# A change to a kernel

A Trainium2 kernel in raw Bass. Each change is traced through the code before it is run; then its result is given, and at the end why.

## The inputs

From the reference program:

~~~python
kernel_name = 'mk_lm_tower_d1_tok_ids512_r4_48e948'
~~~

The reference program's inputs, by name, type and shape:

~~~text
x: int32 [16, 512]
L0_tok_emb_table: float32 [16, 89]
L0_tok_proj_w: float32 [528, 39]
L0_tok_proj_b: float32 [39]
L0_attn_W_qkv: float32 [128, 384]
L0_attn_b_qkv: float32 [384]
L0_attn_W_out: float32 [128, 128]
L0_attn_b_out: float32 [128]
L0_ffn_router_w: float32 [128, 8]
L0_ffn_router_b: float32 [8]
L0_ffn_Wi: float32 [8, 128, 512]
L0_ffn_Wh: float32 [8, 128, 512]
L0_ffn_b: float32 [8, 512]
L0_ffn_Wo: float32 [8, 128, 128]
L0_ffn_bo: float32 [8, 128]
~~~

## The kernel

This version passes the check below. Parts that the changes do not touch are left out, as marked.

~~~python
import concourse.bass as bass
from concourse import mybir
from contextlib import ExitStack
def lm_tower_kernel(nc, x_ids, frame_ids, emb_table, proj_w, proj_b, w_qkv, b_qkv, w_out, b_out,
# ... lines 5 to 10 stand in the diff
    P = 128
    STEPS, SEQ = x_ids.shape
    VOCAB, D_EMB = 16, 89
    D = w_out.shape[0]
    D_ENC = D - D_EMB
    NFFT, NFREQ = dft.shape[0], dft.shape[2]
# ... lines 17 to 23 left out
    KB = QB + 2 * PAD
    NBLK = TF // QB
    HB = NBLK // 2
    E = wi.shape[0]
    K = 2
    TILES = SEQ // P
    EPS = 1e-5
    W_SCALE, V_SCALE = 2.0 ** 6, 2.0 ** 8
    UNSCALE = 1.0 / (W_SCALE * V_SCALE)
    I, F, G, O = 0, 1, 2, 3
    ORDER = (I, G, F, O)
    HI, LO = 0, 1
    NG = 4
    Q_SCALE = 2.0 ** 4
    SP_AT = dict(ids=0, qbd=6, vz=8, rows=28)
    PE_AT = dict(emb=1, xT=3, qkv=4, summary=7, window=8, feature=14, values=18, proj=21, x2T=23,
                 logits=24, maskT=27, bias=29)
    ACT_AT = dict(h=1, xT=3, qkv=4, split=5, summary=9, window=11, pr_hi=15, feature=16, x2T=23,
                  choice=25, maskT=27)
    DVE_AT = dict(onehot=0, moments=1, xn=2, pw=5, q_lo=5, kv_lo=6, v_win=7, w_max=8, s_max=9, s_sub=10, w_sum=11,
# ... lines 44 to 49 stand in the diff
    with ctx:
        def sb(name, shape, dt=f32):
            return ctx.enter_context(nc.sbuf_tensor(name, shape, dt))
        def pb(name, shape, dt=f32):
            return ctx.enter_context(nc.psum_tensor(name, shape, dt))
        def sem(name):
# ... lines 56 to 72 stand in the diff
        stats = sb("stats", [P, TILES, 6])
        mv = sb("mv", [P, TILES, 2])
        veps = sb("veps", [P, TILES])
        spare = sb("spare", [P, 1])
        rstd = sb("rstd", [P, TILES])
        xn = sb("xn", [P, TILES, D])
        xnT = sb("xnT", [P, SEQ])
        qT = sb("qT", [P, SEQ])
        kw = sb("kw", [P, NW])
        kf = sb("kf", [P, TF + 2 * PAD])
# ... lines 83 to 88 stand in the diff
        red3 = sb("red3", [P, NW])
        oW = sb("oW", [P, NW])
        qbd = sb("qbd", [P, HEADS * TF])
        vz = sb("vz", [P, P * NBLK])
        vwin = sb("vwin", [P, NBLK * 32])
        pr = sb("pr", [P, NBLK * KB])
        prT = vwin
# ... lines 96 to 105 stand in the diff
        pair16 = lambda ap, n: ap.bitcast(f16).rearrange("p (n v) -> p n v", n=n, v=2)
        qp16, qbd16, vz16 = pair16(qperm, TF), pair16(qbd[:, :], HEADS * TF), pair16(vz[:, :], P * NBLK)
        vp = ew[:, 0:TF + 2 * PAD]
        vp16, pr16, prT16 = pair16(vp, TF + 2 * PAD), pair16(pr[:, :], NBLK * KB), pair16(prT[:, :], NBLK * KB)
        khl = xn[:, :, :].rearrange("p t d -> p (t d)").bitcast(f16)[:, 0:2 * (TF + 2 * PAD)] \
# ... lines 111 to 119 left out
        ident = sb("ident", [P, P])
# ... lines 121 to 123 left out
        bandb = sb("bandb", [P, KB], bf16)
        par_sb = sb("par_sb", [P, 2])
        m8_sb = sb("m8_sb", [P, E])
# ... lines 127 to 138 stand in the diff
        mag = vz[0:NFREQ, 0:VOCAB * NBJ]
        dft_sb = tmp[0:NFFT, 2, 0:2 * NFREQ]
# ... lines 141 to 155 stand in the diff
        s_const = sem("s_const")
        s_stft_in = sem("s_stft_in")
        s_zero = sem("s_zero")
        s_whi = sem("s_whi")
        s_wlo = sem("s_wlo")
        s_prep = sem("s_prep")
        s_oh64 = sem("s_oh64")
        s_dft_hi = sem("s_dft_hi")
        s_dft_lo = sem("s_dft_lo")
        s_dft = sem("s_dft")
        s_sq = sem("s_sq")
        s_msq = sem("s_msq")
        s_mag = sem("s_mag")
        s_encT = sem("s_encT")
        s_encT_sb = sem("s_encT_sb")
        s_enc = sem("s_enc")
        s_enc_sb = sem("s_enc_sb")
        s_enc_out = sem("s_enc_out")
        s_czero = sem("s_czero")
        s_mask_in = [sem("s_mask_in0"), sem("s_mask_in1")]
        s_xm = sem("s_xm")
        s_gate = sem("s_gate")
        s_tanh = sem("s_tanh")
        s_u = sem("s_u")
        s_v = sem("s_v")
        s_c = sem("s_c")
        s_tc = sem("s_tc")
# ... lines 183 to 206 stand in the diff
            (wqkv_sb[:, :], w_qkv), (bqkv_sb[:, :], b_qkv), (wout_sb[:, :], w_out),
            (rw_sb[:, :], router_w), (rb_sb[:, :], row(router_b).to_broadcast([P, E])), (bo_sb[:, :], bo),
            (bout_sb[:, :], row(b_out)), (ident[:, :], ident_dram), (hones[:, :], head_ones), (band_sb[:, :], band),
            (par_sb[:, :], parity), (m8_sb[:, :], expert_m8), (vcol[:, :], vocab_col),
            (bias_sb[:, :, :], b_lstm),
            (rows[0:ENC0 + NFR, :], frame_rows), (table[0:ENC0 + NFR, :], emb_table),
# ... lines 213 to 215 left out
        def _(sp):
            def load(dst, src, s):
                sp.dma_start(dst, src).then_inc(s, 16)
            load(fid, frame_ids, s_stft_in)
            load(dft_sb, dft.rearrange("n c f -> n (c f)"), s_stft_in)
            load(vrow, vocab_rows, s_stft_in)
            load(pw_sb.rearrange("f (v o) -> f v o", v=VOCAB), proj_w.rearrange("(f v) o -> f v o", v=VOCAB), s_stft_in)
            load(pbias, proj_b.rearrange("(n a) -> n a", a=1), s_stft_in)
            for dst, src in consts:
# ... lines 225 to 231 stand in the diff
            sp.wait_ge(s_enc_out, 32)
            def front(t, b):
                if t == SP_AT["ids"]:
                    sp_ids(b)
                if t == SP_AT["qbd"]:
                    sp.wait_ge(S["qlo"], b + 1)
                    if not is_zero(b):
                        sp.wait_ge(S["S"], b)
                    for h in range(HEADS):
                        load(qbd[DH * h:DH * h + DH, h * TF:(h + 1) * TF], qperm[DH * h:DH * h + DH, :], S["qbd"])
                if t == SP_AT["vz"]:
                    sp.wait_ge(S["vwin"], b + 1)
                    if not is_zero(b):
                        sp.wait_ge(S["O"], b)
                    for g in range(4):
                        load(vz[32 * g:32 * g + 32, g * KB * NBLK:(g + 1) * KB * NBLK], vwin[32 * g:32 * g + 32, :], S["vz"])
                if t == SP_AT["rows"]:
# ... lines 249 to 274 stand in the diff
            def step(s, par, first, last):
                for t in range(NG * E):
                    e, g = t // NG, t % NG
                    if t == 8 and not first:
                        store(s - 1, 1 - par)
                    if not last:
                        front(t, s + 1)
                    if g == 1 and e < E - 2:
# ... lines 283 to 293 stand in the diff
        def _(pe):
            mm = nc.tensor.matmul
            pe.wait_ge(s_stft_in, 80)
# ... lines 297 to 317 left out
            def front(t, b):
                b1 = b + 1
                if t == PE_AT["emb"]:
                    pe.wait_ge(S["onehot"], b1)
# ... lines 322 to 332 left out
                if t == PE_AT["qkv"]:
                    pe.wait_ge(S["xnT"], b1)
                    for j, dst, s in ((0, FA[:, 0, :], "qp"), (1, FA[:, 1, :], "kp"), (2, FB[:, :], "vp")):
                        mm(dst, wqkv_sb[:, j * D:(j + 1) * D], xnT[:, :], start=True, stop=True).then_inc(S[s], 1)
                if t == PE_AT["summary"]:
                    pe.wait_ge(S["pw"], b1)
                    pe.wait_ge(S["v"], b1)
                    mm(FB[:, :], hones[:, :], prod[:, :], start=True, stop=True).then_inc(S["sw"], 1)
# ... lines 341 to 354 left out
                if t == PE_AT["feature"]:
                    pe.wait_ge(S["pf"], b1)
                    mm(FB[:, 0:TF], hones[:, :], prod[:, 0:TF], start=True, stop=True).then_inc(S["sf"], 1)
                if t == PE_AT["values"]:
# ... lines 359 to 364 left out
                    last.then_inc(S["O"], 1)
# ... lines 366 to 382 left out
                if t == PE_AT["maskT"]:
                    pe.wait_ge(S["mwc"], b1)
# ... lines 385 to 387 left out
                    for i in range(TILES):
                        last = nc.tensor.transpose(FA[0:E, 1, i * P:(i + 1) * P], mw[:, i, :], ident[:, :])
                    last.then_inc(S["mwp"], 1)
                if t == PE_AT["bias"]:
                    pe.wait_ge(S["wT"], b1)
                    for i in range(TILES):
                        last = mm(FA[:, 0, i * D:(i + 1) * D], wT[:, i * P:(i + 1) * P], bo_sb[:, :], start=True, stop=True)
# ... lines 395 to 403 stand in the diff
                        pe.wait_ge(s_hlo, s * E + e - E + 1)
                parts = [(wi_sb, lambda k, v: xm[:, e % 2, k, v, :])]
                if not first:
                    parts.append((wh_sb, lambda k, v: Hs[:, e, v, k * SEQ:(k + 1) * SEQ]))
                seq = []
                for w, mov in parts:
# ... lines 410 to 437 stand in the diff
            pe.wait_ge(s_zero, 1)
# ... lines 439 to 449 stand in the diff
            act.wait_ge(s_stft_in, 80)
            A(dft16[:, HI, :], dft_sb, ACT.Copy, scale=V_SCALE).then_inc(s_dft_hi, 1)
            for c in range(NSC):
# ... lines 453 to 455 left out
                for r in range(2):
                    A(sq[:, r, :], gates[0:NFREQ, c % 2, r * SEQ:r * SEQ + SC], ACT.Square,
                      scale=1.0 / V_SCALE).then_inc(s_sq, 1)
            act.wait_ge(s_msq, NSC)
            A(mag, mag, ACT.Sqrt).then_inc(s_mag, 1)
            def front(t, b):
                b1 = b + 1
                if t == ACT_AT["h"]:
                    act.wait_ge(S["emb"], b1)
                    if not is_zero(b):
                        act.wait_ge(S["h2"], b)
                    A(h_sb[:, :, :].rearrange("p t d -> p (t d)"), FB[:, :], ACT.Copy).then_inc(S["hsb"], 1)
                if t == ACT_AT["xT"]:
                    act.wait_ge(S["xnTp"], b1)
                    A(xnT[:, :], FB[:, :], ACT.Copy).then_inc(S["xnT"], 1)
                if t == ACT_AT["qkv"]:
                    act.wait_ge(s_prep, 4)
                    act.wait_ge(S["qp"], b1)
                    if not is_zero(b):
                        act.wait_ge(S["S"], b)
                    A(qT[:, :], FA[:, 0, :], ACT.Identity, bias=bqkv_sb[:, 0:1], scale=DH ** -0.5).then_inc(S["q"], 1)
# ... lines 477 to 482 stand in the diff
                    A(kw[:, :], FA[:, 1, 0:NW], ACT.Identity, bias=bqkv_sb[:, 1:2])
                    A(kf[:, PAD:PAD + TF], FA[:, 1, NW:SEQ], ACT.Identity, bias=bqkv_sb[:, 1:2]).then_inc(S["k"], 1)
                    act.wait_ge(S["vp"], b1)
                    A(vw[:, :], FB[:, 0:NW], ACT.Identity, bias=bqkv_sb[:, 2:3])
# ... lines 487 to 493 stand in the diff
                    A(vp16[:, :, HI], vf[:, :], ACT.Copy, scale=Q_SCALE).then_inc(S["vhi"], 1)
                if t == ACT_AT["summary"]:
                    act.wait_ge(S["dw"], b1)
                    A(ew[:, :], prod[:, :], ACT.Exp).then_inc(S["ew"], 1)
                if t == ACT_AT["window"]:
                    act.wait_ge(S["dS"], b1)
                    A(pr[:, :], pr[:, :], ACT.Exp, scale=1.0 / (Q_SCALE * Q_SCALE)).then_inc(S["eS"], 1)
                if t == ACT_AT["pr_hi"]:
                    act.wait_ge(S["pn"], b1)
                    A(pr16[:, :, HI], vwin[:, :], ACT.Copy, scale=V_SCALE).then_inc(S["phi"], 1)
                if t == ACT_AT["feature"]:
                    act.wait_ge(S["df"], b1)
                    A(ew[:, 0:TF], prod[:, 0:TF], ACT.Exp).then_inc(S["ef"], 1)
                if t == ACT_AT["x2T"]:
                    act.wait_ge(S["x2p"], b1)
                    A(x32[:, :], FB[:, :], ACT.Copy).then_inc(S["x32"], 1)
                    A(xs[:, par_of(b), HI, :], FB[:, :], ACT.Copy, scale=V_SCALE).then_inc(S["xhi"], 1)
                if t == ACT_AT["choice"]:
                    act.wait_ge(S["dd"], b1)
                    A(m4[:, 6, :], m4[:, 5, :], ACT.Exp).then_inc(S["ed"], 1)
# ... lines 514 to 545 stand in the diff
                    if not last:
                        front(t, s + 1)
            par_of = lambda b: PAR[0]
            PAR = [0]
            def split_w_hi(src, dst, f, s_load):
                    act.wait_ge(s_load, 16)
                    v = src.rearrange("p a (b n) -> p (a b) n", b=2)
                    for c0, c1, half in ((0, 2, 0.5), (2, 3, 1.0), (3, 4, 0.5)):
                        A(dst[:, :, HI, c0 * P:c1 * P], v[:, :, c0 * P:c1 * P], ACT.Copy,
                          scale=W_SCALE * f * half).then_inc(s_whi, 1)
            split_w_hi(wi_st, wi_sb, 1.0, s_wi_load)
            act.wait_ge(s_encT, 1)
            A(encT, FA[0:D_ENC, 0, 0:NBJ], ACT.Identity, bias=pbias).then_inc(s_encT_sb, 1)
            act.wait_ge(s_enc, 1)
            A(encA, FA[:, 1, 0:D_ENC], ACT.Copy).then_inc(s_enc_sb, 1)
# ... lines 561 to 576 stand in the diff
            TT, TS, STT = V.tensor_tensor, V.tensor_scalar, V.scalar_tensor_tensor
            dve.wait_ge(s_stft_in, 80)
            NV = VOCAB // 3 + 1
            for v0 in range(0, VOCAB, NV):
                v1 = min(VOCAB, v0 + NV)
                TT(onehot64[:, v0 * NBJ:v1 * NBJ].rearrange("p (v n) -> p v n", n=NBJ),
                   fid.rearrange("p (a n) -> p a n", a=1).to_broadcast([NFFT, v1 - v0, NBJ]),
                   vrow[:, v0:v1].rearrange("p (v a) -> p v a", a=1).to_broadcast([NFFT, v1 - v0, NBJ]),
                   ALU.is_equal).then_inc(s_oh64, 1)
                if v0 == 0:
                    dve.wait_ge(s_dft_hi, 1)
                    STT(out=dft16[:, LO, :], in0=dft_sb, scalar=V_SCALE, in1=dft16[:, HI, :],
                        op0=ALU.mult, op1=ALU.subtract).then_inc(s_dft_lo, 1)
            V.memset(ones1[:, :], 1.0).then_inc(s_prep, 1)
            dve.wait_ge(s_const, 16 * len(consts))
            V.tensor_copy(identb[:, :], ident[:, :]).then_inc(s_prep, 1)
            V.tensor_copy(bandb[:, :], band_sb[:, :]).then_inc(s_prep, 1)
            TS(bqkv_sb[:, 0:1], bqkv_sb[:, 0:1], DH ** -0.5, None, ALU.mult)
            TS(bias_sb[:, :, I:F + 1], bias_sb[:, :, I:F + 1], 0.5, None, ALU.mult)
            TS(bias_sb[:, :, O:O + 1], bias_sb[:, :, O:O + 1], 0.5, None, ALU.mult).then_inc(s_prep, 1)
            for c in range(NSC):
                dve.wait_ge(s_sq, 2 * c + 2)
                TT(mag[:, c * SC:(c + 1) * SC], sq[:, 0, :], sq[:, 1, :], ALU.add).then_inc(s_msq, 1)
            def split_w_lo(a, b):
                parts = [(src.rearrange("p a (b n) -> p (a b) n", b=2)[:, :, c0 * P:c1 * P],
# ... lines 602 to 608 stand in the diff
                        op0=ALU.mult, op1=ALU.subtract).then_inc(s_wlo, 1)
            def wait(name, n):
                dve.wait_ge(S[name], n)
            def norm_stats(src, names):
                for i in range(TILES):
# ... lines 614 to 618 left out
            def bc(ap, n, c):
                return ap.rearrange("p (n a) -> p n a", a=1).to_broadcast([P, n, c])
            def front(t, b, q):
                b1 = b + 1
                if t == DVE_AT["onehot"]:
# ... lines 624 to 630 stand in the diff
                    wait("bnst", b1)
                    V.memset(spare[:, :], 0.0)
                    for i in range(TILES):
                        last = V.bn_aggr(mv[:, i, :], stats[:, i, :])
                    last.then_inc(S["bnag"], 1)
                    wait("bnag", b1)
                    TS(veps[:, :], mv[:, :, 1], EPS, None, ALU.add).then_inc(S["veps"], 1)
# ... lines 638 to 644 left out
                if t == DVE_AT["pw"]:
# ... lines 646 to 649 left out
                    TT(p3[:, :, 1:CH + 1], bc(qT[:, 0:NW], NW, CH), c3(kf[:, PAD:PAD + TF], NW), ALU.mult).then_inc(S["pw"], 1)
                if t == DVE_AT["q_lo"]:
                    wait("qhi", b1)
                    STT(out=qp16[:, :, LO].rearrange("p (q j) -> p j q", j=NBLK),
                        in0=qT[:, NW:SEQ].rearrange("p (j q) -> p j q", j=NBLK), scalar=Q_SCALE,
                        in1=qp16[:, :, HI].rearrange("p (q j) -> p j q", j=NBLK),
                        op0=ALU.mult, op1=ALU.subtract).then_inc(S["qlo"], 1)
                if t == DVE_AT["kv_lo"]:
                    wait("khi", b1)
                    STT(out=khl[:, LO, :], in0=kf[:, :], scalar=Q_SCALE, in1=khl[:, HI, :],
                        op0=ALU.mult, op1=ALU.subtract).then_inc(S["klo"], 1)
                    wait("vhi", b1)
                    STT(out=vp16[:, :, LO], in0=vf[:, :], scalar=Q_SCALE, in1=vp16[:, :, HI],
                        op0=ALU.mult, op1=ALU.subtract).then_inc(S["vlo"], 1)
                if t == DVE_AT["v_win"]:
                    if not is_zero(b):
                        wait("O", b)
                    wait("vlo", b1)
                    win = bass.AP(tensor=vp.tensor, offset=vp.offset, ap=[list(vp.ap[0]), [QB, NBLK], [1, KB]])
                    V.transpose(vwin[:, :].rearrange("p (c j) -> p j c", j=NBLK), win).then_inc(S["vwin"], 1)
                if t == DVE_AT["w_max"]:
                    wait("sw", b1)
                    s3 = c3(FB[:, :], NW)
                    V.tensor_reduce(red[:, :], s3, axis=X, op=ALU.max).then_inc(S["mw"], 1)
                    wait("mw", b1)
                    TT(c3(prod[:, :], NW), s3, bc(red[:, :], NW, CH + 1), ALU.subtract).then_inc(S["dw"], 1)
                if t == DVE_AT["w_sum"]:
                    wait("ew", b1)
                    e3 = c3(ew[:, :], NW)
                    V.tensor_reduce(red[:, :], e3, axis=X, op=ALU.add).then_inc(S["rw"], 1)
                    wait("rw", b1)
                    V.reciprocal(red2[:, :], red[:, :]).then_inc(S["iw"], 1)
                    p3 = c3(prod[:, :], NW)
                    TT(p3[:, :, 0], e3[:, :, 0], vw[:, :], ALU.mult)
                    TT(p3[:, :, 1:CH + 1], e3[:, :, 1:CH + 1], c3(vf[:, PAD:PAD + TF], NW), ALU.mult).then_inc(S["ow"], 1)
                if t == DVE_AT["w_out"]:
                    wait("ow", b1)
                    p3 = c3(prod[:, :], NW)
                    V.tensor_reduce(red3[:, :], p3, axis=X, op=ALU.add).then_inc(S["owr"], 1)
# ... lines 689 to 750 left out
                if t == DVE_AT["moments2"]:
# ... lines 752 to 754 left out
                    TT(h2[:, q, :, :].rearrange("p t d -> p (t d)"), FB[:, :],
                       h_sb[:, :, :].rearrange("p t d -> p (t d)"), ALU.add).then_inc(S["h2"], 1)
                    wait("h2", b1)
# ... lines 758 to 764 left out
                    TS(veps[:, :], mv[:, :, 1], EPS, None, ALU.add).then_inc(S["veps2"], 1)
                if t == DVE_AT["x_lo"]:
                    wait("xhi", b1)
                    STT(out=xs[:, q, LO, :], in0=FB[:, :], scalar=V_SCALE, in1=xs[:, q, HI, :],
                        op0=ALU.mult, op1=ALU.subtract).then_inc(S["xlo"], 1)
                L, EQ, IX, K1, L2, EQ2, IX2, K2 = (lg[:, i, :, :] for i in range(8))
# ... lines 771 to 773 left out
                if t == DVE_AT["choice1"]:
                    wait("lgp", b1)
                    TT(L, FA[:, 1, 0:TILES * E].rearrange("p (t e) -> p t e", e=E),
                       rb_sb[:, :].rearrange("p (a e) -> p a e", a=1).to_broadcast([P, TILES, E]), ALU.add).then_inc(S["lg"], 1)
                    wait("lg", b1)
                    V.tensor_reduce(M(0), L, axis=X, op=ALU.max).then_inc(S["m1"], 1)
                    wait("m1", b1)
                    TT(EQ, L, Mb(0), ALU.is_ge).then_inc(S["eq1"], 1)
                    wait("eq1", b1)
                    TT(IX, EQ, e8, ALU.mult).then_inc(S["ix1"], 1)
                    wait("ix1", b1)
                    V.tensor_reduce(M(1), IX, axis=X, op=ALU.min).then_inc(S["im1"], 1)
                if t == DVE_AT["choice2"]:
                    wait("im1", b1)
                    TT(K1, e8, Mb(1), ALU.is_equal).then_inc(S["k1"], 1)
                    wait("k1", b1)
                    STT(out=L2, in0=K1, scalar=-3.0e38, in1=L, op0=ALU.mult, op1=ALU.add).then_inc(S["l2"], 1)
                    wait("l2", b1)
                    V.tensor_reduce(M(2), L2, axis=X, op=ALU.max).then_inc(S["m2"], 1)
                    wait("m2", b1)
                    TT(M(5), M(2), M(0), ALU.subtract).then_inc(S["dd"], 1)
                    TT(EQ2, L2, Mb(2), ALU.is_ge).then_inc(S["eq2"], 1)
                    wait("eq2", b1)
                    TT(IX2, EQ2, e8, ALU.mult).then_inc(S["ix2"], 1)
                    wait("ix2", b1)
                    V.tensor_reduce(M(3), IX2, axis=X, op=ALU.min).then_inc(S["im2"], 1)
                    wait("im2", b1)
                    TT(K2, e8, Mb(3), ALU.is_equal).then_inc(S["k2"], 1)
                if t == DVE_AT["weights"]:
                    wait("ed", b1)
                    TS(M(7), M(6), 1.0, None, ALU.add).then_inc(S["sd"], 1)
                    wait("sd", b1)
                    V.reciprocal(M(8), M(7)).then_inc(S["w0"], 1)
                    wait("w0", b1)
                    TT(M(9), M(8), M(6), ALU.mult).then_inc(S["w1"], 1)
                    wait("w1", b1)
                    wait("k2", b1)
                    TT(IX, K1, Mb(8), ALU.mult).then_inc(S["wa"], 1)
                    TT(IX2, K2, Mb(9), ALU.mult).then_inc(S["wb"], 1)
                    V.tensor_copy(mk[:, :, 0:E], K1)
# ... lines 814 to 821 stand in the diff
                    TT(flat, flat, FA[:, 0, :], ALU.add).then_inc(S["h2b"], 1)
            def masked_input(s, e, par, xfirst):
                dve.wait_ge(s_mask_in[e % 2], s * (16 * E // 2) + 16 * (e // 2 + 1))
# ... lines 825 to 845 stand in the diff
                    return
# ... lines 847 to 895 stand in the diff
                        input_part(s, e, first)
                    if g == 2 and not first:
                        cell(s, e)
            dve.wait_ge(s_zero, 1)
            for t in range(NG * E):
                front(t, 0, 0)
                if t == DVE_AT["moments"]:
                    split_w_lo(0, 4)
# ... lines 904 to 920 stand in the diff
            G_.memset(kf[:, 0:PAD], 0.0)
            G_.memset(kf[:, PAD + TF:], 0.0)
# ... lines 923 to 935 left out
            def step(s, par, first, last):
                if not last:
                    for t in range(NG * E):
                        front(t, s + 1)
# ... lines 940 to 946 stand in the diff
    from concourse import mybir as mb
    from concourse.bass_utils import run_bass_kernel_spmd as run
    ids = np.ascontiguousarray(inputs["x"])
    STEPS, SEQ = ids.shape
    NFFT, VOCAB, ENC0, D_EMB, D = 64, 16, 32, 89, 128
    NFR, NFREQ, P, DH, PAD, QB, E = SEQ // NFFT + 1, NFFT // 2 + 1, 128, 16, 8, 16, 8
# ... lines 953 to 987 left out
    for name, a in data.items():
        a = np.ascontiguousarray(a)
        arrays["in_" + name] = a
        args.append(nc.dram_tensor("in_" + name, a.shape, mb.dt.from_np(a.dtype), kind="ExternalInput").ap())
    args.append(nc.dram_tensor("out_dram", (STEPS, SEQ, D), mb.dt.float32, kind="ExternalOutput").ap())
# ... lines 993 to 995 left out
~~~

## The check

Each version is built for the chip and then run in the instruction-level simulator with its race detector on. The run must end, and the outputs must be finite and agree with the reference within bounds. A version can fail by a data race, a semaphore race, a deadlock, NaN or inf, wrong values, a read of memory that it has not written, or a refusal by the build. The simulator fills memory that was never written with NaN and refuses most reads of bytes that still belong to an earlier tile.

## Change 1, to the kernel above

~~~diff
--- before.py
+++ after.py
@@ -5,6 +5,7 @@
                     router_w, router_b, wi, wh, b_lstm, wo, bo,
                     dft, vocab_col, vocab_rows, frame_rows, ident_dram, head_ones, band, parity, expert_m8, out):
     f32, f16, bf16, i32 = mybir.dt.float32, mybir.dt.float16, mybir.dt.bfloat16, mybir.dt.int32
+    u16 = mybir.dt.uint16
     ALU = mybir.AluOpType
     ACT = mybir.ActivationFunctionType
     X = mybir.AxisListType.X
@@ -44,6 +45,7 @@
                   w_out=12, s_sum=13, s_norm=14, f_max=15, p_lo=16, p_T=16, f_sum=17, f_part=18, attn=19,
                   moments2=21, xn2=22, x_lo=24, choice1=25, choice2=25, weights=26, bias=30)
     MASKS_AT = 29
+    YT_AT, YBACK_AT, YADD_AT = 4, 5, 6
     XM_AT = 30
     ENC0 = 32
     ctx = ExitStack()
@@ -56,17 +58,18 @@
             return ctx.enter_context(nc.semaphore(name))
         wi_sb = sb("wi_sb", [P, E, 2, 4 * P], f16)
         wh_sb = sb("wh_sb", [P, E, 2, 4 * P], f16)
-        wo_sb = sb("wo_sb", [P, E, 2, P], f16)
+        wo_sb = sb("wo_sb", [P, E, P])
         bias_sb = sb("bias_sb", [P, E, 4])
         C = sb("C", [P, E, K * SEQ])
         Hs = sb("Hs", [P, E, 2, K * SEQ], f16)
-        tmp = sb("tmp", [P, 5, K * SEQ])
+        tmp = sb("tmp", [P, 4, K * SEQ])
         masks = sb("masks", [P, 2, K, SEQ], f16)
         xm = sb("xm", [P, 2, K, 2, SEQ], f16)
         xs = sb("xs", [P, 2, 2, SEQ], f16)
         h2 = sb("h2", [P, 2, TILES, D])
-        wy = sb("wy", [P, 2, TILES, K, E])
-        ids = sb("ids", [VOCAB, SEQ], i32)
+        rowk1 = sb("rowk1", [P, 2, SEQ], f16)
+        roww = sb("roww", [P, 2, SEQ])
+        z32 = sb("z32", [P, SEQ])
         rows = sb("rows", [ENC0 + NFR, SEQ])
         table = sb("table", [ENC0 + NFR, D])
         h_sb = sb("h_sb", [P, TILES, D])
@@ -83,6 +86,7 @@
         vw = sb("vw", [P, NW])
         vf = sb("vf", [P, TF + 2 * PAD])
         prod = sb("prod", [P, NW * (CH + 1)])
+        ids = prod[0:VOCAB, :].bitcast(i32)
         ew = sb("ew", [P, NW * (CH + 1)])
         red = sb("red", [P, NW])
         red2 = sb("red2", [P, NW])
@@ -96,10 +100,11 @@
         wred = sb("wred", [P, 3, NBLK])
         attn = sb("attn", [P, SEQ])
         x32 = xnT
-        lg = sb("lg", [P, 8, TILES, E])
+        lg = pr[:, 0:8 * TILES * E].rearrange("p (i t e) -> p i t e", i=8, t=TILES)
         m4 = sb("m4", [P, 10, TILES])
-        mk = sb("mk", [P, TILES, K * E])
-        mw = sb("mw", [P, TILES, E])
+        mk = pr[:, 256:256 + TILES * K * E].rearrange("p (t e) -> p t e", t=TILES)
+        mw = pr[:, 320:320 + TILES * E].rearrange("p (t e) -> p t e", t=TILES)
+        yT_sb = pr[:, 0:SEQ]
         mrow = ew[0:K * E, 0:SEQ // 2].bitcast(f16)
         wT = attn[0:E, :]
         qperm = attn[:, 0:TF]
@@ -127,12 +132,11 @@
         vcol = sb("vcol", [VOCAB, 1])
         mhalf = sb("mhalf", [P, TILES])
         gates = pb("gates", [P, 2, K * SEQ])
-        yp = pb("yp", [P, TILES, D])
+        yp = pb("yp", [P, SEQ])
         FB = pb("FB", [P, SEQ])
         FA = pb("FA", [P, 2, SEQ])
         stage = C[:, :, :]
         wi_st, wh_st = stage[:, 0:4, :], stage[:, 4:8, :]
-        wo_st = xm[:, 0, :, :, :].rearrange("p k v t -> p (k v t)").bitcast(f32)
         NBJ = STEPS * NFR
         fid = tmp[0:NFFT, 2, 512:512 + NBJ].bitcast(i32)
         onehot64 = qbd[0:NFFT, 0:VOCAB * NBJ // 2].bitcast(f16)
@@ -141,15 +145,16 @@
         dft16 = tmp[0:NFFT, 2, 256:256 + 2 * NFREQ].bitcast(f16).rearrange("n (v f) -> n v f", v=2)
         vrow = tmp[0:NFFT, 2, 128:128 + VOCAB]
         pw_sb = tmp[0:NFREQ, 3, 0:VOCAB * D_ENC]
-        pbias = tmp[0:D_ENC, 4, 0:1]
-        encT = tmp[0:D_ENC, 4, 512:512 + NBJ]
-        encA = tmp[:, 4, 128:128 + D_ENC]
-        encB = tmp[0:NBJ - P, 4, 256:256 + D_ENC]
+        pbias = tmp[0:D_ENC, 3, 900:901]
+        encT = tmp[0:D_ENC, 3, 640:640 + NBJ]
+        encA = tmp[:, 3, 800:800 + D_ENC]
+        encB = tmp[0:NBJ - P, 3, 848:848 + D_ENC]
         SC = 384
         NSC = VOCAB * NBJ // SC
         sq = tmp[0:NFREQ, 0:2, 0:SC]
         enc_dram = nc.dram_tensor("enc_scratch", (NBJ, D_ENC), f32, kind="Internal").ap()
         mask_dram = nc.dram_tensor("mask_scratch", (STEPS, K * E, SEQ), f16, kind="Internal").ap()
+        mw_dram = nc.dram_tensor("mw_scratch", (STEPS, E, SEQ), f32, kind="Internal").ap()
         s_wi_load = sem("s_wi_load")
         s_wh_load = sem("s_wh_load")
         s_wo_load = sem("s_wo_load")
@@ -183,24 +188,31 @@
         s_h = sem("s_h")
         s_hhi = sem("s_hhi")
         s_hlo = sem("s_hlo")
+        s_row_in = [sem("s_row_in0"), sem("s_row_in1")]
+        s_sel = sem("s_sel")
+        s_z = sem("s_z")
+        s_wohalf = sem("s_wohalf")
         s_y = sem("s_y")
+        s_yT = sem("s_yT")
+        s_yback = sem("s_yback")
         s_yadd = sem("s_yadd")
         s_out = sem("s_out")
         names = """ids enc onehot emb hsb bnst bnag veps rstd xn xnTp xnT qp kp vp q k v qbd vwin vz
             pw sw mw dw ew rw iw ow owr ow_c pf sf mf df ef rf if_ uf S mS dS eS rS iS prT O of0 of1
             khi vhi qhi qlo klo vlo pn phi plo cf attn proj h2 bnst2 bnag2 veps2 rstd2 xn2 x2p xhi x32 xlo lgp lg m1 eq1 ix1 im1 k1 l2 m2
-            eq2 ix2 im2 k2 dd ed sd w0 w1 wa wb wt mwc mwp mrow wT mout bp h2b wys"""
+            eq2 ix2 im2 k2 dd ed sd w0 w1 wa wb wt mwc mwp mrow wT mout bp h2b"""
         S = {n: sem("f_" + n) for n in names.split()}
         def is_zero(b):
             return isinstance(b, int) and b == 0
         def is_one(b):
             return isinstance(b, int) and b == 1
-        def run_steps(eng, step):
-            step(0, 0, True, False)
-            with eng.Fori(0, (STEPS - 2) // 2) as pair:
-                step(pair * 2 + 1, 1, False, False)
-                step(pair * 2 + 2, 0, False, False)
-            step(STEPS - 1, (STEPS - 1) % 2, False, True)
+        def run_steps(step):
+            for s in range(STEPS):
+                step(s, s % 2, s == 0, s == STEPS - 1)
+        def gates_to(s, e, g):
+            if s == 0:
+                return e * (NG - 1) + (g + 1 if g < 2 else NG - 1)
+            return E * (NG - 1) + ((s - 1) * E + e) * NG + g + 1
         def row(ap):
             return ap.rearrange("(a n) -> a n", a=1)
         consts = [
@@ -225,7 +237,7 @@
                 load(dst, src, s_const)
             load(wi_st.rearrange("p a (b n) -> p (a b) n", b=2), wi.rearrange("e i n -> i e n"), s_wi_load)
             load(wh_st.rearrange("p a (b n) -> p (a b) n", b=2), wh.rearrange("e i n -> i e n"), s_wh_load)
-            load(wo_st.rearrange("p (e n) -> p e n", e=E), wo.rearrange("e i n -> i e n"), s_wo_load)
+            load(wo_sb[:, :, :], wo.rearrange("e i n -> i e n"), s_wo_load)
             sp.wait_ge(s_enc_sb, 2)
             load(enc_dram[0:P, :], encA, s_enc_out)
             load(enc_dram[P:NBJ, :], encB, s_enc_out)
@@ -249,26 +261,39 @@
                     sp.wait_ge(S["mrow"], b + 1)
                     sp.wait_ge(s_enc_out, 32)
                     load(mask_dram[bass.ds(b, 1), :, :].rearrange("a r t -> (a r) t"), mrow[:, :], S["mout"])
+                    sp.wait_ge(S["wT"], b + 1)
+                    load(mw_dram[b, :, :], wT, S["mout"])
             def sp_ids(b):
                 if not is_zero(b):
                     sp.wait_ge(S["onehot"], b)
                     sp.wait_ge(S["emb"], b)
+                    sp.wait_ge(S["ef"], b)
                 sp.wait_ge(s_enc_out, 32)
-                load(ids[:, :], x_ids[bass.ds(b, 1), :].to_broadcast([VOCAB, SEQ]), S["ids"])
+                load(ids, x_ids[bass.ds(b, 1), :].to_broadcast([VOCAB, SEQ]), S["ids"])
                 load(table[ENC0:ENC0 + NFR, D_EMB:D],
                      enc_dram.rearrange("(b j) o -> b j o", j=NFR)[bass.ds(b, 1), :, :].rearrange("a j o -> (a j) o"),
                      S["enc"])
             def mask_in(s, e):
                 if e == 0:
-                    sp.wait_ge(S["mout"], (s + 1) * 16)
+                    sp.wait_ge(S["mout"], (s + 1) * 32)
                 if e >= 2 or not is_zero(s):
                     sp.wait_ge(s_xm, s * E + e - 1)
                 sp.wait_ge(s_enc_out, 32)
                 src = mask_dram[bass.ds(s, 1), :, :].rearrange("a (k e) t -> (a k) e t", k=K)[:, e, :]
                 sp.dma_start(masks[:, e % 2, :, :], src.rearrange("(a k) t -> a k t", a=1)
                              .to_broadcast([P, K, SEQ])).then_inc(s_mask_in[e % 2], 16)
+            def rows_in(s, e):
+                if e == 0:
+                    sp.wait_ge(S["mout"], (s + 1) * 32)
+                n = s * E + e
+                if n >= 2:
+                    sp.wait_ge(s_z, n - 1)
+                sp.dma_start(rowk1[:, e % 2, :], mask_dram[s, E + e:E + e + 1, :].to_broadcast([P, SEQ])) \
+                    .then_inc(s_row_in[e % 2], 16)
+                sp.dma_start(roww[:, e % 2, :], mw_dram[s, e:e + 1, :].to_broadcast([P, SEQ])) \
+                    .then_inc(s_row_in[e % 2], 16)
             def store(s, par):
-                sp.wait_ge(s_yadd, (s + 1) * (K * E))
+                sp.wait_ge(s_yadd, s + 1)
                 sp.wait_ge(s_enc_out, 32)
                 sp.dma_start(out[bass.ds(s, 1), :, :].rearrange("a (t p) d -> p (a t) d", p=P),
                              h2[:, par, :, :]).then_inc(s_out, 16)
@@ -283,11 +308,16 @@
                         mask_in(s, e + 2)
                     if t in (MASKS_AT, MASKS_AT + 1) and not last:
                         mask_in(s + 1, t - MASKS_AT)
+                    if g == 3 and e < E - 1:
+                        rows_in(s, e + 1)
+                    elif g == 3 and not last:
+                        rows_in(s + 1, 0)
             for t in range(NG * E):
                 front(t, 0)
             mask_in(0, 0)
             mask_in(0, 1)
-            run_steps(sp, step)
+            rows_in(0, 0)
+            run_steps(step)
             store(STEPS - 1, (STEPS - 1) % 2)
             sp.wait_ge(s_out, 16 * STEPS)
         @block.tensor
@@ -395,9 +425,10 @@
                     last.then_inc(S["bp"], 1)
             def unit_gate(s, e, g, first):
                 gate = ORDER[g]
-                slot = g % 2
-                if not (first and e == 0 and g < 2):
-                    pe.wait_ge(s_tanh, s * (E * NG) + e * NG + g - 1)
+                n = gates_to(s, e, g)
+                slot = (n - 1) % 2
+                if n > 2:
+                    pe.wait_ge(s_tanh, n - 2)
                 if g == 0:
                     pe.wait_ge(s_xm, s * E + e + 1)
                     if not first:
@@ -410,28 +441,30 @@
                     for wpart, vpart in ((HI, HI), (HI, LO), (LO, HI)):
                         for k in range(K):
                             seq.append((w[:, e, wpart, gate * P:(gate + 1) * P], mov(k, vpart), k))
-                for n, (w, v, k) in enumerate(seq):
-                    last = mm(gates[:, slot, k * SEQ:(k + 1) * SEQ], w, v, start=(n < K), stop=(n >= len(seq) - K))
+                for i, (w, v, k) in enumerate(seq):
+                    last = mm(gates[:, slot, k * SEQ:(k + 1) * SEQ], w, v, start=(i < K), stop=(i >= len(seq) - K))
                 last.then_inc(s_gate, 1)
-            def unit_y(s, e, k, yfirst):
-                pe.wait_ge(s_hlo, s * E + e + 1)
-                if not yfirst:
-                    pe.wait_ge(s_yadd, s * (E * K) + e * K + k)
+            def unit_y(s, e):
+                pe.wait_ge(s_z, s * E + e + 1)
+                if e == 0 and s:
+                    pe.wait_ge(s_yadd, s)
+                mm(yp[:, :], wo_sb[:, e, :], z32[:, :], start=(e == 0), stop=(e == E - 1)).then_inc(s_y, 1)
+            def y_back(s):
+                pe.wait_ge(s_yT, s + 1)
                 for i in range(TILES):
-                    tok = slice(k * SEQ + i * P, k * SEQ + (i + 1) * P)
-                    mm(yp[:, i, :], Hs[:, e, HI, tok], wo_sb[:, e, HI, :], start=True, stop=False)
-                    mm(yp[:, i, :], Hs[:, e, HI, tok], wo_sb[:, e, LO, :], start=False, stop=False)
-                    last = mm(yp[:, i, :], Hs[:, e, LO, tok], wo_sb[:, e, HI, :], start=False, stop=True)
-                last.then_inc(s_y, 1)
+                    last = nc.tensor.transpose(yp[:, i * P:(i + 1) * P], yT_sb[:, i * P:(i + 1) * P], ident[:, :])
+                last.then_inc(s_yback, 1)
             def step(s, par, first, last):
                 for t in range(NG * E):
                     e, g = t // NG, t % NG
-                    unit_gate(s, e, g, first)
-                    if g in (1, 3):
-                        if e >= 2:
-                            unit_y(s, e - 2, g // 2, first and e == 2 and g == 1)
-                        elif not first:
-                            unit_y(s - 1, e - 2 + E, g // 2, False)
+                    if not first or ORDER[g] != F:
+                        unit_gate(s, e, g, first)
+                    if g == 3 and e:
+                        unit_y(s, e - 1)
+                    elif g == 3 and not first:
+                        unit_y(s - 1, E - 1)
+                    if t == YBACK_AT and not first:
+                        y_back(s - 1)
                     if not last:
                         front(t, s + 1)
             pe.wait_ge(s_const, 16 * len(consts))
@@ -439,11 +472,11 @@
             pe.wait_ge(s_prep, 4)
             for t in range(NG * E):
                 front(t, 0)
-            pe.wait_ge(s_wlo, 8)
-            run_steps(pe, step)
-            for e in (E - 2, E - 1):
-                for k in range(K):
-                    unit_y(STEPS - 1, e, k, False)
+            pe.wait_ge(s_wlo, 7)
+            pe.wait_ge(s_wohalf, 1)
+            run_steps(step)
+            unit_y(STEPS - 1, E - 1)
+            y_back(STEPS - 1)
         @block.scalar
         def _(act):
             A = nc.scalar.activation
@@ -477,6 +510,7 @@
                     act.wait_ge(S["q"], b1)
                     if not is_zero(b):
                         act.wait_ge(S["bp"], b)
+                        act.wait_ge(S["mout"], 32 * b)
                     A(qp16[:, :, HI].rearrange("p (q j) -> p j q", j=NBLK),
                       qT[:, NW:SEQ].rearrange("p (j q) -> p j q", j=NBLK), ACT.Copy, scale=Q_SCALE).then_inc(S["qhi"], 1)
                     act.wait_ge(S["kp"], b1)
@@ -487,7 +521,7 @@
                     A(vf[:, PAD:PAD + TF], FB[:, NW:SEQ], ACT.Identity, bias=bqkv_sb[:, 2:3]).then_inc(S["v"], 1)
                 if t == ACT_AT["split"]:
                     if not is_zero(b):
-                        act.wait_ge(S["mout"], 16 * b)
+                        act.wait_ge(S["mout"], 32 * b)
                     act.wait_ge(S["k"], b1)
                     A(khl[:, HI, :], kf[:, :], ACT.Copy, scale=Q_SCALE).then_inc(S["khi"], 1)
                     act.wait_ge(S["v"], b1)
@@ -514,32 +548,43 @@
                 if t == ACT_AT["maskT"]:
                     act.wait_ge(S["mwp"], b1)
                     if not is_zero(b):
-                        act.wait_ge(S["mout"], 16 * b)
+                        act.wait_ge(S["mout"], 32 * b)
                     A(mrow[:, :], FB[0:K * E, :], ACT.Copy).then_inc(S["mrow"], 1)
                     A(wT[:, :], FA[0:E, 1, :], ACT.Copy).then_inc(S["wT"], 1)
             def gate_tanh(s, e, g, first):
                 gate = ORDER[g]
-                act.wait_ge(s_gate, s * (E * NG) + e * NG + g + 1)
+                n = gates_to(s, e, g)
+                act.wait_ge(s_gate, n)
                 if not (first and e == 0):
                     if gate == O:
-                        act.wait_ge(s_hlo, s * E + e)
+                        act.wait_ge(s_z, s * E + e)
+                    elif gate == F:
+                        act.wait_ge(s_h, s * E + e)
                     else:
                         act.wait_ge(s_c, s * E + e)
-                A(tmp[:, gate, :], gates[:, g % 2, :], ACT.Tanh, bias=bias_sb[:, e, gate:gate + 1],
+                A(tmp[:, gate, :], gates[:, (n - 1) % 2, :], ACT.Tanh, bias=bias_sb[:, e, gate:gate + 1],
                   scale=UNSCALE).then_inc(s_tanh, 1)
             def cell_tanh(s, e):
                 act.wait_ge(s_c, s * E + e + 1)
-                A(tmp[:, 4, :], C[:, e, :], ACT.Tanh, scale=0.5).then_inc(s_tc, 1)
+                if s == 0 and e:
+                    act.wait_ge(s_h, e)
+                A(tmp[:, F, :], C[:, e, :], ACT.Tanh, scale=0.5).then_inc(s_tc, 1)
             def split_hi(s, e):
                 act.wait_ge(s_h, s * E + e + 1)
                 A(Hs[:, e, HI, :], tmp[:, O, :], ACT.Copy, scale=V_SCALE).then_inc(s_hhi, 1)
+            def y_out(s):
+                act.wait_ge(s_y, (s + 1) * E)
+                A(yT_sb, yp[:, :], ACT.Copy).then_inc(s_yT, 1)
             def step(s, par, first, last):
                 for t in range(NG * E):
                     e, g = t // NG, t % NG
-                    gate_tanh(s, e, g, first)
-                    if g == 0 and e:
+                    if not first or ORDER[g] != F:
+                        gate_tanh(s, e, g, first)
+                    if t == YT_AT and not first:
+                        y_out(s - 1)
+                    if g == 0 and e and not last:
                         split_hi(s, e - 1)
-                    elif g == 0 and not first:
+                    elif g == 0 and not e and not first:
                         split_hi(s - 1, E - 1)
                     if g == 3:
                         cell_tanh(s, e)
@@ -561,16 +606,13 @@
             A(encB, FA[0:NBJ - P, 1, 64:64 + D_ENC], ACT.Copy).then_inc(s_enc_sb, 1)
             act.wait_ge(s_const, 16 * len(consts))
             split_w_hi(wh_st, wh_sb, 0.5, s_wh_load)
-            act.wait_ge(s_wo_load, 16)
-            A(wo_sb[:, :, HI, :], wo_st.rearrange("p (e n) -> p e n", e=E), ACT.Copy,
-              scale=W_SCALE * 0.5).then_inc(s_whi, 1)
             for t in range(NG * E):
                 front(t, 0)
             def step_p(s, par, first, last):
                 PAR[0] = 1 - par
                 step(s, par, first, last)
-            run_steps(act, step_p)
-            split_hi(STEPS - 1, E - 1)
+            run_steps(step_p)
+            y_out(STEPS - 1)
         @block.vector
         def _(dve):
             V = nc.vector
@@ -602,7 +644,6 @@
                           dst[:, :, :, c0 * P:c1 * P], W_SCALE * f * half)
                          for src, dst, f in ((wi_st, wi_sb, 1.0), (wh_st, wh_sb, 0.5))
                          for c0, c1, half in ((0, 2, 0.5), (2, 3, 1.0), (3, 4, 0.5))]
-                parts.append((wo_st.rearrange("p (e n) -> p e n", e=E), wo_sb[:, :, :, :], W_SCALE * 0.5))
                 for n, (src, dst, scale) in list(enumerate(parts))[a:b]:
                     dve.wait_ge(s_whi, n + 1)
                     STT(out=dst[:, :, LO, :], in0=src, scalar=scale, in1=dst[:, :, HI, :],
@@ -624,7 +665,7 @@
                     wait("ids", 16 * b1)
                     if not is_zero(b):
                         wait("emb", b)
-                    TS(rows[0:VOCAB, :], ids[:, :], vcol[:, 0:1], None, ALU.is_equal).then_inc(S["onehot"], 1)
+                    TS(rows[0:VOCAB, :], ids, vcol[:, 0:1], None, ALU.is_equal).then_inc(S["onehot"], 1)
                 if t == DVE_AT["moments"]:
                     wait("hsb", b1)
                     norm_stats(lambda i: h_sb[:, i, :], ("bnst",))
@@ -814,8 +855,6 @@
                     V.tensor_copy(mk[:, :, E:2 * E], K2)
                     wait("wb", b1)
                     TT(mw[:, :, :], IX, IX2, ALU.add).then_inc(S["mwc"], 1)
-                    TS(wy[:, q, :, 0, :], IX, UNSCALE, None, ALU.mult)
-                    TS(wy[:, q, :, 1, :], IX2, UNSCALE, None, ALU.mult).then_inc(S["wys"], 1)
                 if t == DVE_AT["bias"]:
                     wait("bp", b1)
                     flat = h2[:, q, :, :].rearrange("p t d -> p (t d)")
@@ -825,21 +864,22 @@
                 if e == 0:
                     dve.wait_ge(S["xlo"], s + 1)
                 if not xfirst:
-                    dve.wait_ge(s_gate, s * (E * NG) + (e - 1) * NG)
+                    n = s * E + e - 2
+                    dve.wait_ge(s_gate, gates_to(n // E, n % E, NG - 1))
                 xv = xs[:, par, :, :].rearrange("p (a v) t -> p a v t", a=1).to_broadcast([P, K, 2, SEQ])
                 mv_ = masks[:, e % 2, :, :].rearrange("p k (a t) -> p k a t", a=1).to_broadcast([P, K, 2, SEQ])
                 TT(xm[:, e % 2, :, :, :], xv, mv_, ALU.mult).then_inc(s_xm, 1)
             def hidden(s, e):
                 dve.wait_ge(s_tc, s * E + e + 1)
-                dve.wait_ge(s_tanh, s * (E * NG) + e * NG + 4)
-                STT(out=tmp[:, O, :], in0=tmp[:, O, :], scalar=1.0, in1=tmp[:, 4, :],
+                dve.wait_ge(s_tanh, gates_to(s, e, 3))
+                STT(out=tmp[:, O, :], in0=tmp[:, O, :], scalar=1.0, in1=tmp[:, F, :],
                     op0=ALU.add, op1=ALU.mult).then_inc(s_h, 1)
             def hidden_lo(s, e):
                 dve.wait_ge(s_hhi, s * E + e + 1)
                 STT(out=Hs[:, e, LO, :], in0=tmp[:, O, :], scalar=V_SCALE, in1=Hs[:, e, HI, :],
                     op0=ALU.mult, op1=ALU.subtract).then_inc(s_hlo, 1)
             def input_part(s, e, first):
-                dve.wait_ge(s_tanh, s * (E * NG) + e * NG + 2)
+                dve.wait_ge(s_tanh, gates_to(s, e, 1))
                 if first:
                     STT(out=C[:, e, :], in0=tmp[:, I, :], scalar=1.0, in1=tmp[:, G, :],
                         op0=ALU.add, op1=ALU.mult).then_inc(s_c, 1)
@@ -847,49 +887,51 @@
                 STT(out=tmp[:, I, :], in0=tmp[:, I, :], scalar=1.0, in1=tmp[:, G, :],
                     op0=ALU.add, op1=ALU.mult).then_inc(s_u, 1)
             def cell(s, e):
-                dve.wait_ge(s_tanh, s * (E * NG) + e * NG + 3)
+                dve.wait_ge(s_tanh, gates_to(s, e, 2))
                 STT(out=tmp[:, F, :], in0=tmp[:, F, :], scalar=1.0, in1=C[:, e, :],
                     op0=ALU.add, op1=ALU.mult).then_inc(s_v, 1)
                 dve.wait_ge(s_v, s * E + e - E + 1)
                 dve.wait_ge(s_u, s * E + e - E + 1)
                 STT(out=C[:, e, :], in0=tmp[:, F, :], scalar=0.5, in1=tmp[:, I, :],
                     op0=ALU.mult, op1=ALU.add).then_inc(s_c, 1)
-            def add_y(s, e, k, par):
-                y1 = s * (E * K) + e * K + k
-                dve.wait_ge(s_y, y1 + 1)
-                if e == 0 and k == 0:
-                    dve.wait_ge(S["h2b"], s + 1)
+            def chosen(s, e):
+                n = s * E + e
+                dve.wait_ge(s_row_in[e % 2], 32 * (s * (E // 2) + e // 2 + 1))
+                if s < STEPS - 1:
+                    dve.wait_ge(s_hlo, n + 1)
                 else:
-                    dve.wait_ge(s_yadd, y1)
-                for i in range(TILES):
-                    last = STT(out=h2[:, par, i, :], in0=yp[:, i, :], scalar=wy[:, par, i, k, e:e + 1],
-                               in1=h2[:, par, i, :], op0=ALU.mult, op1=ALU.add)
-                last.then_inc(s_yadd, 1)
+                    dve.wait_ge(s_h, n + 1)
+                V.copy_predicated(tmp[:, O, 0:SEQ], rowk1[:, e % 2, :].bitcast(u16), tmp[:, O, SEQ:2 * SEQ]).then_inc(s_sel, 1)
+                if n:
+                    dve.wait_ge(s_y, n)
+                dve.wait_ge(s_sel, n + 1)
+                TT(z32[:, :], tmp[:, O, 0:SEQ], roww[:, e % 2, :], ALU.mult).then_inc(s_z, 1)
+            def add_y(s, par):
+                dve.wait_ge(s_yback, s + 1)
+                dve.wait_ge(S["h2b"], s + 1)
+                flat = h2[:, par, :, :].rearrange("p t d -> p (t d)")
+                TT(flat, flat, yp[:, :], ALU.add).then_inc(s_yadd, 1)
             def step(s, par, first, last):
                 for t in range(NG * E):
                     e, g = t // NG, t % NG
-                    if g == 0:
-                        if e >= 3:
-                            add_y(s, e - 3, 1, par)
-                        elif not first:
-                            add_y(s - 1, e - 3 + E, 1, 1 - par)
                     if g == 0 and e:
                         hidden(s, e - 1)
                     elif g == 0 and not first:
                         hidden(s - 1, E - 1)
                     if g == 1 and e < E - 1:
                         masked_input(s, e + 1, par, first and e == 0)
-                    if g == 1 and e:
+                    if g == 1 and e and not last:
                         hidden_lo(s, e - 1)
-                    elif g == 1 and not first:
+                    elif g == 1 and not e and not first:
                         hidden_lo(s - 1, E - 1)
                     if t == XM_AT and not last:
                         masked_input(s + 1, 0, 1 - par, False)
-                    if g == 2:
-                        if e >= 2:
-                            add_y(s, e - 2, 0, par)
-                        elif not first:
-                            add_y(s - 1, e - 2 + E, 0, 1 - par)
+                    if g == 2 and e:
+                        chosen(s, e - 1)
+                    elif g == 2 and not first:
+                        chosen(s - 1, E - 1)
+                    if t == YADD_AT and not first:
+                        add_y(s - 1, 1 - par)
                     if not last:
                         front(t, s + 1, 1 - par)
                     if g == 1:
@@ -904,17 +946,15 @@
                 if t == DVE_AT["w_max"]:
                     split_w_lo(4, 6)
                 if t == DVE_AT["moments2"]:
-                    split_w_lo(6, 7)
-                    dve.wait_ge(s_wlo, 7)
+                    dve.wait_ge(s_wo_load, 16)
+                    TS(wo_sb[:, :, :], wo_sb[:, :, :], 0.5, None, ALU.mult).then_inc(s_wohalf, 1)
+                    dve.wait_ge(s_wlo, 6)
                     V.memset(Hs[:, 0, 0, 0:2], 0.0).then_inc(s_wlo, 1)
             masked_input(0, 0, 0, True)
-            run_steps(dve, step)
+            run_steps(step)
             hidden(STEPS - 1, E - 1)
-            hidden_lo(STEPS - 1, E - 1)
-            add_y(STEPS - 1, E - 3, 1, (STEPS - 1) % 2)
-            for e in (E - 2, E - 1):
-                for k in range(K):
-                    add_y(STEPS - 1, e, k, (STEPS - 1) % 2)
+            chosen(STEPS - 1, E - 1)
+            add_y(STEPS - 1, (STEPS - 1) % 2)
         @block.gpsimd
         def _(pool):
             G_ = nc.gpsimd
@@ -940,7 +980,7 @@
             pool.wait_ge(s_zero, 1)
             for t in range(NG * E):
                 front(t, 0)
-            run_steps(pool, step)
+            run_steps(step)
 def kernel(**inputs):
     import numpy as np
     import concourse.bacc as bacc
~~~

### Trace

1. Hunks in order.
 - u16 alias; YT_AT, YBACK_AT, YADD_AT = 4, 5, 6.
 - `wo_sb` becomes f32 [P,E,P]; `tmp` goes from 5 slots to 4; `wy` and the `ids` tile go; `rowk1`, `roww`, `z32` arrive.
 - `ids` is placed in `prod`; `lg`, `mk`, `mw`, `yT_sb` in `pr`.
 - `yp` becomes [P,SEQ]; `wo_st` goes; the encoder scratch moves to tmp slot 3; `mw_dram` is new.
 - New semaphores s_row_in[2], s_sel, s_z, s_wohalf, s_yT, s_yback; `wys` goes. `run_steps` is unrolled; `gates_to` is new.
 - SP: wo load, second mout DMA, `rows_in`, store count.
 - PE: gate counts, `unit_y`, `y_back`.
 - ACT: mout 32, F and O waits, `cell_tanh` into tmp[F], `y_out`; the wo split is dropped.
 - DVE: wy writes dropped, `chosen`, one `add_y` per step, `s_wohalf`, s_wlo total.
 - Pool: `run_steps(step)`.

2. Sizes. PSUM: gates 16·SEQ, yp 4·SEQ, FB 4·SEQ, FA 8·SEQ bytes fill 16 KiB at SEQ = 512. `yp` still holds 512 fp32, one bank. NBJ = 16·9 = 144 fits `encB` and NSC = 6, so STEPS = 16. SBUF per partition: minus 4096 (tmp), 512 (wy), 2048 (ids), 1024, 256, 128 (lg, mk, mw) = −8064; plus 2048 + 4096 + 2048 = +8192. Net growth is 128 bytes; `wo_sb` stays 4096. Left-out tiles prevent an exact total.

3. Encoder scratch in slot 3: pw 0:624, encT 640:784, encA 800:839, encB 848:887, pbias 900. They are disjoint. Could the O tanh overwrite encA before its DMA reads it? SP waits `s_enc_out, 32` before any mask load, and the first gate needs s_xm, which needs masks. Ordered.

4. Gate counts. Step 0 omits F: e=0 gives g0→1, g1→2, g3→3; e=7 ends at 24. Step 1, e=0 gives 25..28; step 15, e=7 ends at 24 + 480 = 504. Slot is (n−1)%2 on both PE and ACT, and PE waits s_tanh ≥ n−2, the previous user of that slot. `masked_input` uses n = s·8+e−2: (0,2) waits gate 3; (1,0) waits for expert 6 of step 0; (1,1) for expert 7. Those are the last readers of each xm half. Counts agree.

5. tmp[F] now holds both the F gate and tanh(C). Could a new value overwrite one still needed? The F tanh waits `s_h, s*E+e`, after the previous `hidden` read. `cell_tanh` waits s_c, incremented after `cell` reads tmp[F]; in step 0, where there is no F tanh, `if s == 0 and e: act.wait_ge(s_h, e)` covers it.

6. tmp[O] is altered in place by `copy_predicated`. Could `split_hi` on ACT still be reading? `chosen` waits s_hlo n+1, and `hidden_lo` waits s_hhi. Step 15 drops both splits, and `chosen` waits s_h there; `split_hi(14,7)` and `hidden_lo(14,7)` still run at t=0 and 1, and `chosen(14,7)` takes the s_hlo branch with 120. PE needs at most 15·8+7−8+1 = 120. The next O tanh waits s_z, incremented after every DVE reader. Same-engine read-after-write on DVE is not safe by the drain, per the Trainium skill's VectorE page; `dve.wait_ge(s_sel, n + 1)` supplies the wait.

7. Row buffers. Each parity receives two DMAs of 16 per use. `chosen(s,e)` waits 32·(4s+e//2+1): (0,0) 32, (0,2) 64, (15,7) 2048. Could a later DMA supply the count? `rows_in` for n waits s_z ≥ n−1, meaning `chosen(n−2)` on that parity has finished, so only one pair is in flight. The DMA page's shared-semaphore hazard does not arise, since the full 32 is awaited.

8. mout is now 32 per block, two loads, and the visible waits all use 32. `wT` lies in attn; the first overwriter, `qp16` HI on ACT, has the added wait `S["mout"], 32 * b`. mrow in ew keeps its wait at split. `mw_dram` and `mask_dram` have a slice per step, read after (s+1)·32.

9. `chosen` meaning: row E+e is the k=1 mask, nonzero f16 bits where the second choice is e, so the second half replaces the first. `mw` is K1·w0 + K2·w1, zero for an unchosen expert. z32 is unscaled h doubled, times the expert's `mw` row in `roww`; `wo_sb` is halved by the TS, which waits s_wo_load 16, and PE waits s_wohalf. UNSCALE is no longer needed, because neither operand is scaled. Values agree.

10. `yp` accumulation: start at e=0, stop at e=7, nothing else touching that bank between. unit_y(s,0) comes at t=7 and unit_y(s,7) at t=3 of the next step. ACT reads after s_y 8(s+1); PE transposes into `yp` after s_yT; DVE reads after s_yback; the next unit_y e=0 waits s_yadd ≥ s. No two engines overlap on the bank. z32 rewriting waits s_y n.

11. `pr` sharing: lg 0:256, mk 256:320, mw 320:352, yT 0:512. Does `y_out(s−1)` at t=4 destroy mk or mw of block s? ACT waited mwp for that block at t=27 of the previous step, and mwp sits on the last transpose; the skill's TensorE page says matmuls complete in program order. Does block s+1 overwrite yT before `y_back` reads it? DVE waits s_yback at t=6, before `s_sub=10`; the exact pr writer is in a left-out line, but the ACT exp waits dS. The removed wy writes were the only IX readers after mwc. The final `y_out(15)` waits s_y 128, after `y_back(14)` in PE order.

12. `ids` in prod: SP reaches t=0 of the next block only after mrow and mout of the former, which lie downstream of its attention; the ef wait adds to that. DVE reads ids at t=0 and rewrites prod at t=5 or later in the same chain. Left-out prod users at w_out/f_max precede proj.

13. Weight counts: s_whi 3+3 = 6, split_w_lo gives 6, memset makes 7, PE waits 7. The wait of 6 before the memset is met by (0,4) and (4,6).

14. Cycle test in step s: split_hi t=0, hidden_lo t=1, chosen t=2, unit_y t=3, y_out t=4, y_back t=5, add_y t=6, store t=8. ACT's O tanh at t=3 needs chosen at t=2; SP's rows_in at t=3 needs the same chosen, whose rows were requested four or more slots earlier. Every edge goes backward; the last step's tail calls follow the same order.

15. Operands: `copy_predicated` has SBUF operands all starting at partition 0, mask viewed as u16. The Trainium skill does not say which mask widths the builder takes; the explicit bitcast meets an integer requirement. Transposes are fp32 into a fp32 bank.

16. Weighing: no fault followed from any step. The riskiest new access is `yT_sb` over lg/mk/mw in `pr`, closed by `act.wait_ge(S["mwp"], b1)` before it and `dve.wait_ge(s_yback, s + 1)` after it. Residual doubt lies in left-out pr and prod users and in the space margin. The forecast is a pass.

Verdict before the run: it passes the check (chance of passing: 78 in 100).

### Result

The version passed the check. It also gave the right result on a Trainium2 chip.

## Why change 1 passed

A near version failed with a data race:

~~~text
RaceCondition: Single-core race (core 0)
WRITE(tmp) without proper synchronization with prior op READ(tmp) which is DVE instruction #131, but this WRITE is only synchronized with DVE instructions through #129.
Prior Instruction I-15075 : DVE TensorScalarPtr wait:S[s_hhi]>=1 out=[dt.float16@Hs_set+1024:[[16384, 128], [1, 1024]]] in=[dt.float32@tmp_set+3072:[[4096, 128], [1, 1024]], 256, dt.float16@Hs_set:[[16384, 128], [1, 1024]]] op0=AluOpType.mult reverse0=False op1=AluOpType.subtract reverse1=False apply_transpose=False is_tensor_scalar_addr=False is_scalar_tensor_tensor=True is_tensor_tensor_scan=False negate_second_output=False  update:S[s_hlo]++1
[cut]
~~~

From that version to this one:

~~~diff
--- before.py
+++ after.py
@@ -585,5 +585,5 @@
                     if g == 0 and e and not last:
                         split_hi(s, e - 1)
-                    elif g == 0 and not first:
+                    elif g == 0 and not e and not first:
                         split_hi(s - 1, E - 1)
                     if g == 3:
@@ -898,5 +898,8 @@
                 n = s * E + e
                 dve.wait_ge(s_row_in[e % 2], 32 * (s * (E // 2) + e // 2 + 1))
-                dve.wait_ge(s_h, n + 1)
+                if s < STEPS - 1:
+                    dve.wait_ge(s_hlo, n + 1)
+                else:
+                    dve.wait_ge(s_h, n + 1)
                 V.copy_predicated(tmp[:, O, 0:SEQ], rowk1[:, e % 2, :].bitcast(u16), tmp[:, O, SEQ:2 * SEQ]).then_inc(s_sel, 1)
                 if n:
~~~

The place most easily broken is `chosen`, which now writes `tmp[:, O, 0:SEQ]` in place with `V.copy_predicated`, while `hidden_lo` just before it on the same engine reads `tmp[:, O, :]`. The deciding rule is that DVE program order alone does not count as ordering; the message applies it to a write after a read, and the skill's VectorE page gives a measured same-engine hazard only for a read after a write. For steps before the last, `dve.wait_ge(s_hlo, n + 1)` holds the write until `hidden_lo` has completed, and since `hidden_lo` waits `s_hhi`, it also covers `split_hi` on ACT.

The near version's `chosen` waited only `s_h, n + 1`. Its other differing line, the `elif` in ACT's `step`, changes only the last step, so it does not make a race against the first `hidden_lo`. Its message names the prior read: DVE #131, waiting `S[s_hhi]>=1`, writing `Hs` and incrementing `s_hlo`, which is the first `hidden_lo`. The write to `tmp` was synchronized only through #129. The message does not name the writer; it is very likely the `copy_predicated` of `chosen(0, 0)`, the next DVE write into that slot.

In the last step no hi/lo split of its own hidden state runs, so `s_h` is enough there. Whether the near version would misbehave on a chip: not run.

The trace in hindsight. The forecast was right. Step 6 decided it: it asked whether `split_hi` on ACT still reads `tmp[O]` and found the `s_hlo` wait, the very line the near version lacks, with the last step's `s_h` branch handled. It did not name `hidden_lo`'s own read on DVE, which is the read in the message, but the same wait covers it. Step 3 closes the encoder scratch through the mask loads, and its overwrite question names only `encA`. Steps 2, 11 and 12 leaned on left-out lines: the SBUF total, the writers of `pr` and the late users of `prod`. Step 15 left the mask operand of `copy_predicated` open; the build and the chip run settle that it is accepted and gives the right result, and the build settles the space. The simulator pass settles that its detector found no race in the left-out uses of `pr` and `prod`.

To carry over. When a change makes an instruction overwrite in place a buffer that an earlier instruction on the same VectorE queue reads, check for a wait or an explicit drain that covers that reader's completion, not just the producer's, and check it separately for steps where the reader is skipped.
